# A change to a kernel

A Trainium2 kernel in raw Bass. Each change is traced through the code before it is run; then its result is given, and at the end why.

## The inputs

The reference program's inputs, by name, type and shape:

~~~text
x: float32 [32, 32, 256]
ctx_1024: float32 [32, 257, 256]
mask_BxSxS_ik0: int32 [32, 32, 32]
mask_BxS2_if0: int32 [32, 257]
L0_xattn_Wq1: float32 [256, 512]
L0_xattn_Wk1: float32 [256, 512]
L0_xattn_Wv1: float32 [256, 512]
L0_xattn_Wk2: float32 [256, 512]
L0_xattn_Wv2: float32 [256, 512]
L0_xattn_Wo: float32 [512, 256]
L0_xattn_bo: float32 [256]
L0_attn_Wq: float32 [256, 256]
L0_attn_bq: float32 [256]
L0_attn_Wk: float32 [256, 256]
L0_attn_bk: float32 [256]
L0_attn_Wv: float32 [256, 256]
L0_attn_bv: float32 [256]
L0_attn_Wg: float32 [256, 256]
L0_attn_bg: float32 [256]
L0_attn_gamma: float32 [16]
L0_ffn_gate_w: float32 [8, 256]
L0_ffn_gate_b: float32 [8]
L0_ffn_w1: float32 [8, 256, 1024]
L0_ffn_b1: float32 [8, 1024]
L0_ffn_w2: float32 [8, 1024, 256]
L0_ffn_b2: float32 [8, 256]
L0_ffn_sw1: float32 [256, 1024]
L0_ffn_sb1: float32 [1024]
L0_ffn_sw2: float32 [1024, 256]
L0_ffn_sb2: float32 [256]
L1_xattn_sa_w: float32 [6, 4, 256, 256]
L1_xattn_sa_b: float32 [6, 4, 256]
L1_xattn_ca_w: float32 [6, 4, 256, 256]
L1_xattn_ca_b: float32 [6, 4, 256]
L1_xattn_ln_g: float32 [6, 3, 256]
L1_xattn_ln_b: float32 [6, 3, 256]
L1_xattn_w1: float32 [6, 256, 1024]
L1_xattn_b1: float32 [6, 1024]
L1_xattn_w2: float32 [6, 1024, 256]
L1_xattn_b2: float32 [6, 256]
L1_attn_Wqkv: float32 [256, 768]
L1_attn_Wo: float32 [256, 256]
L1_attn_bo: float32 [256]
L1_ffn_g1: float32 [256]
L1_ffn_be1: float32 [256]
L1_ffn_mix_w: float32 [256, 256]
L1_ffn_mix_b: float32 [256]
L1_ffn_g2: float32 [256]
L1_ffn_be2: float32 [256]
L1_ffn_router_w: float32 [256, 8]
L1_ffn_w1: float32 [8, 256, 1024]
L1_ffn_b1: float32 [8, 1024]
L1_ffn_w2: float32 [8, 1024, 256]
L1_ffn_b2: float32 [8, 256]
L2_xattn_Wk: float32 [256, 256]
L2_xattn_bk: float32 [256]
L2_xattn_Wv: float32 [256, 256]
L2_xattn_bv: float32 [256]
L2_xattn_Wq: float32 [256, 256]
L2_xattn_bq: float32 [256]
L2_xattn_Woff: float32 [80, 256]
L2_xattn_boff: float32 [80]
L2_xattn_Wo: float32 [256, 256]
L2_xattn_bo: float32 [256]
L2_attn_proj_mat: float32 [16, 128]
L2_attn_Wq: float32 [256, 256]
L2_attn_bq: float32 [256]
L2_attn_Wk: float32 [256, 256]
L2_attn_bk: float32 [256]
L2_attn_Wv: float32 [256, 256]
L2_attn_bv: float32 [256]
L2_attn_Wo: float32 [256, 256]
L2_attn_bo: float32 [256]
L2_ffn_w_gate: int32 [768, 256]
L2_ffn_w_up: int32 [768, 256]
L2_ffn_w_down: int32 [256, 768]
L3_xattn_Wq: float32 [256, 256]
L3_xattn_bq: float32 [256]
L3_xattn_Wkv: float32 [512, 256]
L3_xattn_bkv: float32 [512]
L3_xattn_q_gamma: float32 [16]
L3_xattn_q_beta: float32 [16]
L3_xattn_k_gamma: float32 [16]
L3_xattn_k_beta: float32 [16]
L3_xattn_Wproj: float32 [256, 256]
L3_xattn_bproj: float32 [256]
L3_attn_a_logit: float32 [256]
L3_attn_W_dx: float32 [272, 256]
L3_attn_b_dx: float32 [256]
L3_attn_W_x: float32 [272, 256]
L3_attn_b_x: float32 [256]
L3_attn_W_gx: float32 [256, 256]
L3_attn_b_gx: float32 [256]
L3_attn_W_ga: float32 [256, 256]
L3_attn_b_ga: float32 [256]
L3_attn_W_o: float32 [256, 256]
L3_attn_b_o: float32 [256]
L3_ffn_Wq: float32 [256, 256]
L3_ffn_bq: float32 [256]
L3_ffn_Wk: float32 [256, 256]
L3_ffn_bk: float32 [256]
L3_ffn_Wv: float32 [256, 256]
L3_ffn_bv: float32 [256]
L3_ffn_Wp: float32 [256, 256]
L3_ffn_bp: float32 [256]
L3_ffn_Wr: float32 [15, 256]
L3_ffn_br: float32 [15]
L3_ffn_Ws: float32 [2, 256]
L3_ffn_bs: float32 [2]
L3_ffn_temperature: float32 [16, 1, 1]
L3_ffn_query_embedding: float32 [16, 1, 16]
~~~

## The kernel

This version passes the check below. Parts that the changes do not touch are left out, as marked.

~~~python
from contextlib import ExitStack
import numpy as np
import concourse.bass as bass
from concourse import mybir
F32 = mybir.dt.float32
I32 = mybir.dt.int32
ALU = mybir.AluOpType
ACT = mybir.ActivationFunctionType
AX = mybir.AxisListType
P = 128
NB = 32
LQ = 32
LK = 257
D = 256
DC = D // P
GB = P // LQ
NG = NB // GB
CT = GB * LK
VT = -(-CT // P)
# ... lines 20 to 22 left out
NL = 6
# ... lines 24 to 81 left out
    at, out = 0, {}
# ... lines 83 to 105 left out
def signals(st, nc, tag, names):
    made = {n: st.enter_context(nc.semaphore(f"{tag}_{n}")) for n in names.split()}
    return made, list(made.values())
def end_round(nc, handles):
    nums = sorted(h.num for h in handles)
    at = 0
# ... lines 112 to 116 left out
        at = end + 1
# ... lines 118 to 120 left out
    def link(ins, behind=0):
        count[0] += 1
        ins.then_inc(sem, 1)
        if count[0] > behind:
            eng.wait_ge(sem, count[0] - behind)
# ... lines 126 to 133 left out
def power(E, pool, s, n, out, x, add, exponent="minus_half"):
    pool.wait_ge(s["var_ready"], n + 1)
    E.nc.gpsimd.tensor_scalar(out, x, add, None, ALU.add).then_inc(s["added_eps"], 1)
# ... lines 137 to 140 left out
    E.nc.gpsimd.tensor_tensor(out, out, e, ALU.pow).then_inc(s["power_ready"], 1)
# ... lines 142 to 145 left out
    E.nc.all_engine_barrier(sem_only=True)
def send_for(E, name, pairs):
    if name not in E.loads:
        E.loads[name] = (E.st.enter_context(E.nc.semaphore(f"{name}_weights")), len(pairs))
# ... lines 150 to 153 left out
def fill(E, tag, pairs):
    nc = E.nc
    with ExitStack() as st:
        s, handles = signals(st, nc, tag + "_fill", "filled")
        with nc.Block(no_gpsimd_drain=True) as block:
            @block.vector
            def _(dve):
                for ap, value in pairs:
                    nc.vector.memset(ap, value).then_inc(s["filled"], 1)
                dve.wait_ge(s["filled"], len(pairs))
        end_round(nc, handles)
def joint_attention(E, tag, wq, wk, wv, wo, own_w, rows):
    nc, ps = E.nc, E.ps
# ... lines 167 to 171 left out
    SCORE, TURN, HEAD, JOB = 0, 2, 4, 5
    JB = 8 - JOB
    first = [("n", 0, "act"), ("q", 0, "dve"), ("k1", 0, "act")]
    for K in range(2):
        first += [("K", (K, m), "act") for m in range(M)] + [("V", (K, c), "dve") for c in range(2)] + [("rest", K, "dve")]
    order = {-1: [first]}
    for it in range(T + 2):
# ... lines 179 to 198 left out
        s, handles = signals(st, nc, tag, "n_ready job_done evac_dve evac_act scores_done max_ready exp_done transposed copied_dve copied_act "
                             "pv_done heads_ready turned attn_copied x_done ctx0 ctx1 zeroed dve_step var_ready added_eps power_ready")
        def sb(name, shape):
            return st.enter_context(nc.sbuf_tensor(f"{tag}_{name}", shape, F32))
        n_sb, stats, nT, ytmp = sb("n", [P, D]), sb("stats", [P, 9]), sb("nT", [P, DC, P]), sb("ytmp", [P, D])
        qT, KT = sb("qT", [P, 2, M, P]), sb("KT", [P, 2, GB, M, KS])
        V, rest = sb("V", [P, 3, 2, 8 * dh]), sb("rest", [P, 3, 8 * dh])
        probs, pT = sb("probs", [P, 2, 2, dh + KS]), sb("pT", [P, 2, 2, 3, P])
        negmax, sums, heads, attnT = sb("negmax", [P, 2, 2]), sb("sums", [P, 2, 2]), sb("heads", [P, 2, 2, dh]), sb("attnT", [P, 2, M, P])
# ... lines 208 to 364 left out
                    v.tensor_reduce(negmax[:, K % 2], ps[:, SCORE:SCORE + 2, 0:KS], AX.X, ALU.max, negate=True).then_inc(s["max_ready"], 1)
                def copy_transposed(K):
                    dve.wait_ge(s["transposed"], K + 1)
                    if K >= 2:
                        dve.wait_ge(s["pv_done"], K - 1)
                    v.tensor_copy(pT[:, K % 2, 1].rearrange("p c t -> p (c t)"), ps[:, TURN + 1, 0:3 * P]).then_inc(s["copied_dve"], 1)
# ... lines 371 to 436 left out
                def copy_transposed(K):
                    act.wait_ge(s["transposed"], K + 1)
                    if K >= 2:
                        act.wait_ge(s["pv_done"], K - 1)
                    nc.scalar.copy(pT[:, K % 2, 0].rearrange("p c t -> p (c t)"), ps[:, TURN, 0:3 * P]).then_inc(s["copied_act"], 1)
# ... lines 442 to 462 left out
    nc, ps = E.nc, E.ps
    U = DC * GB
    ROUND = 2
    KC = 3
    PV, JOB = 4, 5
# ... lines 468 to 482 left out
        s, handles = signals(st, nc, tag, "n_ready job_done evac_dve evac_act scores_done max_ready exp_done "
                             "transposed copied_dve copied_act pv_done pv_used heads_ready y_ready x_done spread_ready shares_done "
                             "ctx1 ctx0 dve_step act_step norm_sq logs rstd_ready keys_ready var_ready added_eps power_ready zeroed")
        def sb(name, shape):
            return st.enter_context(nc.sbuf_tensor(f"{tag}_{name}", shape, F32))
        n_sb, stats, nT, qT = sb("n", [P, D]), sb("stats", [P, 9]), sb("nT", [P, DC, P]), sb("qT", [P, DC, P])
        qblk = sb("qblk", [P, 2, DC, GB, 2 * LQ])
        KT, V = sb("KT", [P, 2, DC, CT]), sb("V", [P, 2, VT, D])
        probs, pT = sb("probs", [P, GB, 2, KC * P]), sb("pT", [P, 2, KC, 2 * P])
        negmax = sb("negmax", [P, 2, 2])
        blend, attnT, ytmp = sb("blend", [P, GB, LQ]), sb("attnT", [P, DC, P]), sb("ytmp", [P, D])
        totals, spread = sb("totals", [P, 2, 2, GB]), sb("spread", [P, 2, GB, LQ])
# ... lines 495 to 676 left out
                        v.tensor_reduce(negmax[:, K % 2], ps[:, 0:2, 0:LK], AX.X, ALU.max, negate=True).then_inc(s["max_ready"], 1)
# ... lines 678 to 682 left out
                            last = v.tensor_tensor(spread[:, t], E.c("pick").unsqueeze(1).to_broadcast([P, GB, LQ]), r[:, t].unsqueeze(2).to_broadcast([P, GB, LQ]), ALU.mult)
                        last.then_inc(s["spread_ready"], 1)
                    def copy_transposed(K):
                        dve.wait_ge(s["transposed"], K + 1)
                        if K >= 2:
                            dve.wait_ge(s["pv_done"], K - 1)
                        v.tensor_copy(pT[:, K % 2, :, P:2 * P], ps[:, 3, 0:KC * P].rearrange("p (c t) -> p c t", c=KC)).then_inc(s["copied_dve"], 1)
# ... lines 690 to 697 left out
                        link(v.tensor_scalar(blend[:], both[:, :, 0], E.c("pairmask")[:, 0:1], None, ALU.mult))
                        link(v.scalar_tensor_tensor(blend[:], both[:, :, 1], E.c("pairmask")[:, 1:2], blend[:], ALU.mult, ALU.add))
                        v.tensor_tensor(at, ps[:, PV, D:D + P].rearrange("p (j q) -> p j q", j=GB), blend[:], ALU.mult).then_inc(s["heads_ready"], 1)
# ... lines 701 to 795 left out
def self_attention(E, tag, w, rows, bq=None, bk=None, rope=None, unit_norm=False, query_scale=None,
                   decay=None, gate_bias=None, heads_gate=None, source=None, finish="residual"):
    nc, ps = E.nc, E.ps
# ... lines 799 to 802 left out
        s, handles = signals(st, nc, tag, "n_ready nT_psum nT_ready qk_psum qk_sb v_psum v_ready gate_ready rot_psum squared norm_psum "
                             "qblk_ready scores_done rows_ready shifted exp_done pT_ready pv_done pv_used heads_ready "
                             "attn_ready y_ready dve_step logs rstd_ready var_ready added_eps power_ready")
        def sb(name, shape):
            return st.enter_context(nc.sbuf_tensor(f"{tag}_{name}", [P, ROUND] + shape, F32))
        n_sb, stats, nT = sb("n", [D]), sb("stats", [9]), sb("nT", [DC, P])
        attnT = nT
        qk, v_sb, probs = sb("qk", [4, P]), sb("v", [GB, D]), sb("probs", [16, LQ])
        ytmp = v_sb[:, :, 0]
        tmp, big = sb("tmp", [4, P]), sb("sums", [16])
        pT = tmp.rearrange("p g a b -> p g (a b)")
# ... lines 814 to 816 left out
        own = st.enter_context(nc.sbuf_tensor(f"{tag}_own", [P, DC * GB, 2, LQ], F32))
# ... lines 818 to 954 left out
                        v.tensor_tensor(pr, S, big[:, gi].unsqueeze(2).to_broadcast([P, 16, LQ]), ALU.subtract).then_inc(s["shifted"], 1)
# ... lines 956 to 969 left out
                        v.tensor_reduce(attnT[:, gi].rearrange("p c (j q) -> p (c j) q", q=LQ), own[:].rearrange("p a h q -> p a q h"), AX.X, ALU.add).then_inc(s["heads_ready"], 1)
# ... lines 971 to 989 left out
                            v.tensor_copy(lg[:, 32:49], lg[:, 0:17]).then_inc(s["shifted"], 1)
# ... lines 991 to 1057 left out
def feature_major(E, tag, nT, pre=None, gating=None, extra_bias=None, route=None):
    nc, ps = E.nc, E.ps
    with ExitStack() as st:
        s, handles = signals(st, nc, tag, "n_ready nT_psum nT_ready n1T_psum n1T_ready mix_done logits_done act_in act_out comb_ready combT_psum "
                             "combT_ready b2_done chosen ranked placed dve_step var_ready added_eps power_ready")
# ... lines 1063 to 1067 left out
        if gating:
            gw, gb, kind, comb, b2 = gating
            sc, eq, one1, one2, both, t8, where = (st.enter_context(nc.sbuf_tensor(f"{tag}_{n}", [P, NG, NE], F32)) for n in ("sc", "eq", "one1", "one2", "both", "t8", "where"))
# ... lines 1071 to 1243 left out
def mlp_block(E, s, bufs, nT, steps, chunks, func, glu=False, loads=(), norm=None):
    nc, ps = E.nc, E.ps
# ... lines 1246 to 1330 left out
                    link(v.tensor_tensor(h, h, row("b2"), ALU.add))
# ... lines 1332 to 1357 left out
MLP_SIGNALS = "up_done hid_ready sil_ready down_done added load_a load_b dve_step var_ready added_eps power_ready"
# ... lines 1359 to 1362 left out
    sb = lambda name, shape, dt=F32: st.enter_context(E.nc.sbuf_tensor(f"{tag}_{name}", [P] + shape, dt))
# ... lines 1364 to 1367 left out
def sparse_mixture(E, tag, w12, b1, r, func, nT, shared=None):
# ... lines 1369 to 1373 left out
    WB = len(halves)
    with ExitStack() as st:
        s, handles = signals(st, nc, tag, "rows_0 rows_1 w1_0 w1_1 w1_2 w2_0 w2_1 w2_2 xT_psum xT_ready up_done hid_ready down_done y_ready y_stored_0 y_stored_1 dve_step added")
        def sb(name, shape):
            return st.enter_context(nc.sbuf_tensor(f"{tag}_{name}", [P] + shape, F32))
# ... lines 1379 to 1381 left out
        with nc.Block(no_gpsimd_drain=True) as block:
# ... lines 1383 to 1411 left out
            def _(pe):
                mm, tr = nc.tensor.matmul, nc.tensor.transpose
# ... lines 1414 to 1459 left out
            def _(act):
                for n in range(N):
                    if n >= 2:
                        act.wait_ge(s["down_done"], n - 1)
                    for h in range(2):
                        act.wait_ge(s["up_done"], 2 * n + h + 1)
                        for i in range(4):
                            m = 4 * h + i
                            bias = E.cols[:, r.shared_b1 + m:r.shared_b1 + m + 1] if n < T else b1_sb[:, (n - T) % WB, m:m + 1]
# ... lines 1469 to 1506 left out
                        nc.gpsimd.indirect_dma_start(picked[:, k, g], None, E.sorted_out.rearrange("b p d -> (b p) d"), bass.IndirectOffsetOnAxis(ap=r.place[:, k, g:g + 1], axis=0)).then_inc(r.gathered[g], 16)
# ... lines 1508 to 1516 stand in the diff
        return ("V", i, "dve")
    UNIT_JOBS = [
        [("S0", None, "act"), k_job(0), v_job(0), k_job(1), v_job(1)],
        [("n", None, "act"), ("S1q", None, "dve"), k_job(2), ("S1k", None, "act"), k_job(3)],
        [("q", None, "act"), k_job(4), ("Y", None, "dve")],
# ... lines 1522 to 1531 stand in the diff
    ca_wq, ca_wk, ca_wv, ca_wo = four(E.wA)
    dm_w1, dm_w2 = E.wB[:, 0:2 * FF].rearrange("p (c n) -> p c n", c=DC), E.wB[:, 2 * FF:4 * FF].rearrange("p (c n) -> p c n", c=FC)
    sa_qblk = E.wA[:, 2048:4096].rearrange("p (c h n) -> p c h n", c=DC, h=8)
# ... lines 1535 to 1549 stand in the diff
        floor = sb("floor", [1])
# ... lines 1551 to 1557 stand in the diff
            return (dst, layer_of(name, layer).rearrange("l a (c p) n -> (l p) a c n", p=P)[:, i])
        def cols_from(name, layer, lo, hi, dst):
            return (dst, layer_of(name, layer).rearrange("l p n -> (l p) n")[:, lo:hi])
        def rows_from(name, layer, lo, hi, dst):
            return (dst, layer_of(name, layer)[:, lo:hi].rearrange("l r d -> l (r d)").partition_broadcast(P).rearrange("p l (r d) -> p (l r) d", d=D))
        def loads_of(layer):
            return {
                "w_sa_qk": [weight_from("sa_w", layer, 0, sa_wq), weight_from("sa_w", layer, 1, sa_wk), cols_from("sa_cols", layer, 0, 4, sa_cols[:])],
                "w_sa_v": [weight_from("sa_w", layer, 2, sa_wv)],
# ... lines 1567 to 1573 stand in the diff
                         cols_from("mlp_cols", layer, 0, 8, dm_cols[:]), rows_from("mlp_rows", layer, 0, 3, E.rB[:, 0:3])],
# ... lines 1575 to 1581 stand in the diff
            first_ca = next(i for i, p in enumerate(steps) if p["ca"] is not None)
            c1, c2 = (1, 2) if carry else (0, 0)
            jobs, at = [], {}
# ... lines 1585 to 1591 stand in the diff
                e = jobs[n][4]
                return "evac_" + e, sum(j[4] == e for j in jobs[:n + 1])
# ... lines 1594 to 1600 left out
            def need(eng, name, n):
                if n > 0:
                    eng.wait_ge(s[name], n)
            def need_evacuated(eng, step, kind, arg=None):
                eng.wait_ge(s[evac_count(at[step, kind, arg])[0]], evac_count(at[step, kind, arg])[1])
            def ca_unit(it):
                if it < 0:
                    return (it, 7, (it % U) // GB, it % GB) if carry and it >= -2 else None
                if it >= N * U or steps[it // U]["ca"] is None:
                    return None
                return it - first_ca * U, steps[it // U]["ca"], it % U // GB, it % GB
# ... lines 1612 to 1634 left out
            with nc.Block(no_gpsimd_drain=True) as blk:
                @blk.sync
                def _(sp):
                    def send(name):
                        for dst, src in loads[name]:
                            sp.dma_start(dst, src).then_inc(s[name], 16)
                    for step, parts in enumerate(steps):
# ... lines 1642 to 1648 stand in the diff
                            send("w_ca_o")
                            sp.wait_ge(s["h_dm"], 1)
                            send("w_dm")
                        if step == step5 and "w_sa_qk" in loads:
# ... lines 1653 to 1655 left out
                            sp.wait_ge(s["job_done"], at[step, "S2", None] + 1)
                            send("w_sa_v")
                            sp.wait_ge(s["h_sa"], order_of("sa", step))
                            send("w_sa_o")
                        if step == step6 and "w_ca_q" in loads:
                            need_evacuated(sp, step, "q")
# ... lines 1662 to 1668 stand in the diff
                    for par in range(2):
                        need(sp, f"ctx{par}", 16 * ctx_count(par, N))
                @blk.tensor
                def _(pe):
                    mm, tr = nc.tensor.matmul, nc.tensor.transpose
                    def job(n, step, u, kind, arg, engine):
                        o = ps[:, RING + n % RB]
                        tile = steps[step][PART[kind]]
                        if n >= RB:
                            pe.wait_ge(s[evac_count(n - RB)[0]], evac_count(n - RB)[1])
# ... lines 1679 to 1695 left out
                        elif kind == "K":
                            m, j = arg
                            if arg == (0, 0):
                                need(pe, f"ctx{tile % 2}", 16 * ctx_count(tile % 2, step))
                                need_weights(pe, "w_ca_k", step, step7)
# ... lines 1701 to 1711 stand in the diff
                            for c in range(DC):
                                last = mm(o[:, 0:D], attnT[:, c], ca_wo[:, c], start=c == 0, stop=c == DC - 1)
# ... lines 1714 to 1723 left out
                        elif kind == "S6":
                            need_evacuated(pe, step, "S2")
                            pe.wait_ge(s["pT_ready"], order_of("sa", step))
# ... lines 1727 to 1748 left out
                        last.then_inc(s["job_done"], 1)
                    def scores(it, k, tile, cc, j):
# ... lines 1751 to 1754 left out
                        for r in (0, 2, 1, 3):
                            rows, half = slice(32 * r, 32 * (r + 1)), slice(64 * (r % 2), 64 * (r % 2 + 1))
                            last = mm(ps[half, r // 2, 0:LK], qblk[rows, tile % 2, cc, j], KT[rows, tile % 2, cc, j * LK:(j + 1) * LK], start=True, stop=True)
                        last.then_inc(s["scores_done"], 1)
                    def transposes(k, tile, cc, j):
                        need(pe, "exp_done", 2 * (k + 1))
                        need(pe, "copied_dve", k + c1)
# ... lines 1762 to 1784 stand in the diff
                            scores(it, *ca_unit(it))
                        if ca_unit(it - 1):
# ... lines 1787 to 1792 left out
                def _(dve):
# ... lines 1794 to 1796 left out
                    def norm_statistics(o, kind, n, tile):
                        y = ytmp[kind][:]
                        v.tensor_tensor(y, o[:, 0:D], LN_ROWS[kind][:, 0], ALU.add).then_inc(s["evac_dve"], 1)
                        dve.wait_ge(s["evac_dve"], evac_count(n)[1])
                        link(v.tensor_tensor(y, y, E.h[:, tile], ALU.add))
                        link(v.bn_stats(stats[kind][:, 0:6], y))
                        v.bn_aggr(stats[kind][:, 6:8], stats[kind][:, 0:6]).then_inc(s["var_ready"], 1)
                        norms[0] += 1
                        return norms[0]
                    def norm_apply(kind, count, tile):
                        y = ytmp[kind][:]
                        dve.wait_ge(s["power_ready"], count)
# ... lines 1809 to 1812 left out
                    def take(n, step, u, kind, arg, engine):
# ... lines 1814 to 1817 left out
                        dve.wait_ge(s["job_done"], n + 1)
                        if kind == "S1q":
                            for m in range(DC):
                                last = v.scalar_tensor_tensor(
# ... lines 1822 to 1829 stand in the diff
                            last = v.transpose(sa_sc[:].rearrange("p h k -> p (h k)"), o)
                        elif kind == "S6":
                            both = o.rearrange("p (c j h q) -> p c j h q", c=DC, j=GB, h=2)
# ... lines 1833 to 1841 left out
                        last.then_inc(s["evac_dve"], 1)
                    def maxima(k, tile, cc, j):
                        dve.wait_ge(s["scores_done"], k + 1)
                        v.tensor_reduce(negmax[:, k % 2], ps[:, 0:2, 0:LK], AX.X, ALU.max, negate=True).then_inc(s["max_ready"], 1)
# ... lines 1846 to 1866 stand in the diff
                            last = v.tensor_tensor(
                                qblk[:, steps[step]["prep"] % 2, m].rearrange("p j (h q) -> p j h q", h=2), qT[:, m].rearrange("p (j q) -> p j q", j=GB).unsqueeze(2).to_broadcast([P, GB, 2, LQ]),
                                E.c("qmask32").unsqueeze(1).unsqueeze(3).to_broadcast([P, GB, 2, LQ]), ALU.mult)
                        last.then_inc(s["qblk_ready"], 1)
                    def self_shift(step):
# ... lines 1872 to 1875 left out
                        v.tensor_tensor(sa_sc[:], sa_sc[:], sa_max[:].unsqueeze(2).to_broadcast([P, 16, LQ]), ALU.subtract).then_inc(s["shifted"], 1)
                    def self_shares(step):
                        dve.wait_ge(s["soft_done"], order_of("sa", step))
# ... lines 1879 to 1881 left out
                        v.transpose(sa_pT[:], sa_sc[:].rearrange("p h k -> p (h k)")).then_inc(s["pT_ready"], 1)
                    for it in range(N * U):
                        step, u = it // U, it % U
                        if ca_unit(it):
                            maxima(*ca_unit(it))
                        if ca_unit(it - 1):
                            copy_transposed(*ca_unit(it - 1))
                        for a in jobs_in(it):
                            take(*a)
                        if ca_unit(it - 1):
                            if (it - 1) % GB == GB - 1:
# ... lines 1893 to 1898 stand in the diff
                            self_shift(step)
# ... lines 1900 to 1913 left out
                def _(act):
                    a = nc.scalar.activation
                    def take(n, step, u, kind, arg, engine):
# ... lines 1917 to 1920 left out
                        act.wait_ge(s["job_done"], n + 1)
# ... lines 1922 to 1924 left out
                        elif kind == "K":
                            m, j = arg
                            last = a(KT[:, tile % 2, m, j * LK:(j + 1) * LK], o[:, 0:LK], ACT.Identity, bias=ca_bk[:, m:m + 1])
# ... lines 1928 to 1933 stand in the diff
                        else:
                            for i in range(4):
                                m = 4 * arg + i
                                last = a(hid[:, m], o[:, i * P:(i + 1) * P], ACT.Relu, bias=dm_cols[:, m:m + 1])
# ... lines 1938 to 1952 stand in the diff
                            exponentials(*ca_unit(it))
# ... lines 1954 to 1957 left out
                        if steps[step]["sa"] is not None and u == 3:
                            act.wait_ge(s["shifted"], order_of("sa", step))
                            a(sa_sc[:], sa_sc[:], ACT.Exp).then_inc(s["soft_done"], 1)
            end_round(nc, handles)
        def parts(ca=None, out=None, dm=None, prep=None, sa=None):
# ... lines 1963 to 1968 left out
def decoder(E, A):
    nc = E.nc
    with ExitStack() as st:
        s, handles = signals(st, nc, "dec", "ints dve_step var_ready added_eps power_ready")
        ints = st.enter_context(nc.sbuf_tensor("mask_ints", [P, NG, LQ], I32))
        masked = st.enter_context(nc.sbuf_tensor("mask_zero", [P, NG, LQ], I32))
        stats = st.enter_context(nc.sbuf_tensor("dec_stats", [P, NG, 9], F32))
        with nc.Block(no_gpsimd_drain=True) as block:
            @block.sync
            def _(sp):
                sp.dma_start(ints[:], A["mask_BxSxS_ik0"].rearrange("b q k -> (b q) k").rearrange("(g p) k -> p g k", p=P)).then_inc(s["ints"], 16)
# ... lines 1980 to 2000 left out
def prepare_decay(E, gamma_sb, decay):
    nc = E.nc
    with ExitStack() as st:
        s, handles = signals(st, nc, "decay", "sig act_step neg")
# ... lines 2005 to 2015 left out
def prepare_centred(E, raw, centred, bias_in, bias_out):
    nc, ps = E.nc, E.ps
    with ExitStack() as st:
        s, handles = signals(st, nc, "cent", "done copied")
# ... lines 2020 to 2039 left out
NS = NK * LQ
def sampled_attention(E, A, pack, bo):
    nc, ps = E.nc, E.ps
    T = NB
    PAIR, BACK, RING = 2, 4, 6
# ... lines 2045 to 2052 left out
    first = [("n", 0, "act"), ("q", 0, "dve"), ("off", 0, "dve"), ("own", None, "dve")] + [("KV", (K, c), "act") for K in range(2) for c in range(2)]
# ... lines 2054 to 2075 left out
    with ExitStack() as st:
        s, handles = signals(st, nc, "l2x", "mask_loaded n_ready job_done evac_dve evac_act abs_done hats skv_done skv_copied prod_done exp_done p_ready "
                             "edge_distance pb_done mult_done attn_ready x_done summed diag edges ctx_ready ix_ready stored ctx_back scored "
                             "b0 b1 b2 ctx0 ctx1 ctx2 ctx3 last at0 at1 dve_step pool_step var_ready added_eps power_ready")
        def sb(name, shape, dt=F32):
            return st.enter_context(nc.sbuf_tensor(f"l2x_{name}", shape, dt))
# ... lines 2082 to 2089 left out
        KV = sb("KV", [P, NKV, 2, 512])
# ... lines 2091 to 2483 left out
def fourier_attention(E, w, rows, bq, bk, proj):
# ... lines 2485 to 2491 left out
    with ExitStack() as st:
        s, handles = signals(st, nc, "four", "n_ready nT_psum nT_ready qk_psum qk_ready v_psum v_ready p_done turns_ready rounded frac_ready sin_ready abs_ready cos_ready "
                             "scores_done masked o_done o_ready oT_psum oT_ready y_ready x_done dve_step var_ready added_eps power_ready")
        def sb(name, shape):
            return st.enter_context(nc.sbuf_tensor(f"four_{name}", [P] + shape, F32))
# ... lines 2497 to 2662 left out
def gated_mlp(E, w_ints, up, down):
    nc = E.nc
    HC = HID // P
    with ExitStack() as st:
        s, handles = signals(st, nc, "glu", MLP_SIGNALS)
        t, pre = signals(st, nc, "deq", "scaled")
        nT = st.enter_context(nc.sbuf_tensor("glu_nT", [P, DC, NG * P], F32))
# ... lines 2670 to 2682 left out
def gated_recurrence(E, w, rows):
# ... lines 2684 to 2687 left out
    with ExitStack() as st:
        def sb(name, shape):
            return st.enter_context(nc.sbuf_tensor(f"rec_{name}", [P] + shape, F32))
        nT = sb("nT", [DC, NG * P])
        feature_major(E, "rect", nT)
        s, handles = signals(st, nc, "rec", "expit rest_ready root_ready xh_psum xh_ready gates_psum gates_ready scan_done y_ready x_done dve_step var_ready added_eps power_ready")
# ... lines 2694 to 2696 left out
        with nc.Block(no_gpsimd_drain=True) as block:
# ... lines 2698 to 2748 left out
            def _(dve):
# ... lines 2750 to 2753 left out
                v.tensor_scalar(keep[:], keep[:], -1.0, 1.0, ALU.mult, ALU.add).then_inc(s["var_ready"], 1)
                dve.wait_ge(s["power_ready"], 1)
# ... lines 2756 to 2783 left out
def prepare_softplus(E, out):
    nc = E.nc
    with ExitStack() as st:
        s, handles = signals(st, nc, "sp", "abs exp ln dve_step")
        a = st.enter_context(nc.sbuf_tensor("sp_a", [P, DC], F32))
        with nc.Block(no_gpsimd_drain=True) as block:
# ... lines 2790 to 2798 left out
            def _(act):
                act.wait_ge(s["abs"], 1)
                nc.scalar.activation(a[:], a[:], ACT.Exp, scale=-1.0).then_inc(s["exp"], 1)
                act.wait_ge(s["exp"], 1)
                nc.scalar.activation(a[:], a[:], ACT.Ln, bias=E.c("one")).then_inc(s["ln"], 1)
        end_round(nc, handles)
def build(nc, A, only=None):
    with ExitStack() as st:
        def sb(name, shape, dt=F32):
            return st.enter_context(nc.sbuf_tensor(name, shape, dt))
# ... lines 2809 to 2816 left out
        E.rA, E.rB, E.rC = (sb(f"rows_{k}", [P, ROW, D]) for k in "abc")
        const, cols, small, short = sb("const", [P, CONST_W]), sb("cols", [P, COL_W]), sb("small", [P, SMALL_W]), sb("short", [P, SHORT_W])
# ... lines 2819 to 2824 stand in the diff
        E.col = lambda n: cols[:, COL_AT[n][0]:sum(COL_AT[n])]
        E.small = lambda n: small[:, SMALL_AT[n][0]:sum(SMALL_AT[n])].rearrange("p (c n) -> p c n", c=DC)
# ... lines 2827 to 2850 left out
        E.positions = nc.dram_tensor("positions", (2, NG, GB, 16 * NK * LQ), F32).ap()
# ... lines 2852 to 2858 stand in the diff
        send_for(E, "L0x", L0x + [(L0x_wo, chunked(A["L0_xattn_Wo"]))] + rows(E.rA, 0, ["L0_xattn_bo"]))
        send_for(E, "L0a", L0a + rows(E.rC, 0, ["L0_attn_bv"]))
        await_weights(E, "first")
# ... lines 2862 to 2873 left out
        if run(2):
            with nc.sbuf_tensor("l0f_nT", [P, DC, NG * P], F32) as nT, ExitStack() as own:
# ... lines 2876 to 2887 left out
        if run(5):
            with nc.sbuf_tensor("l1f_nT", [P, DC, NG * P], F32) as nT, ExitStack() as own:
# ... lines 2890 to 2922 left out
        if run(11):
            with nc.sbuf_tensor("softplus", [P, DC], F32) as sp:
# ... lines 2925 to 2929 left out
def arrays_of(inputs):
    a = {k: np.asarray(v) for k, v in inputs.items()}
    f = lambda x: np.ascontiguousarray(x)
    def columns(v):
        return np.asarray(v).reshape(-1, P).T
# ... lines 2935 to 2946 left out
    out = {
# ... lines 2948 to 2961 left out
        "L0_b1": a["L0_ffn_b1"].reshape(NE, FC, P).transpose(0, 2, 1),
        "L1_b1": a["L1_ffn_b1"].reshape(NE, FC, P).transpose(0, 2, 1),
# ... lines 2964 to 2970 stand in the diff
        "mlp_rows": np.stack([a["L1_xattn_b2"], g[:, 2], b[:, 2]], 1),
# ... lines 2972 to 2987 left out
def kernel(**inputs):
# ... lines 2989 to 2992 left out
    A = {k: nc.dram_tensor(f"in_{k}", v.shape, mybir.dt.from_np(v.dtype), kind="ExternalInput").ap() for k, v in arrays.items()}
    A["out"] = nc.dram_tensor("out", (NB * LQ, D), F32, kind="ExternalOutput").ap()
# ... lines 2995 to 2997 left out
~~~

## The check

Each version is built for the chip and then run in the instruction-level simulator with its race detector on. The run must end, and the outputs must be finite and agree with the reference within bounds. A version can fail by a data race, a semaphore race, a deadlock, NaN or inf, wrong values, a read of memory that it has not written, or a refusal by the build. The simulator fills memory that was never written with NaN and refuses most reads of bytes that still belong to an earlier tile.

## Change 1, to the kernel above

~~~diff
--- before.py
+++ after.py
@@ -1508,9 +1508,10 @@
         end_round(nc, handles + [r.scattered] + r.gathered)
 def decoder_layers(E, A, masked):
     nc, ps = E.nc, E.ps
-    KC = 3
+    KC = 2
+    VC = GB * KC
     U = DC * GB
-    PV, RING, RB = 4, 5, 3
+    TURN, PV, RING, RB = 2, 3, 4, 4
     def k_job(i):
         return ("K", (i // GB, i % GB), "act")
     def v_job(i):
@@ -1522,10 +1523,10 @@
         [("S3", None, "dve"), k_job(5), v_job(2), k_job(6)],
         [("D0", None, "act"), v_job(3), v_job(4), v_job(5)],
         [("S2", None, "dve"), ("D1", 0, "act"), k_job(7), v_job(6)],
-        [("S6", None, "dve"), ("D2", 1, "act"), v_job(7), v_job(8)],
+        [("S6", None, "dve"), ("D2", 1, "act"), v_job(7), ("X", None, "act")],
         [("S7", None, "dve"), ("D3", None, "dve")],
     ]
-    PART = {"n": "prep", "q": "prep", "K": "prep", "V": "prep", "Y": "out", "S0": "sa", "S1q": "sa", "S1k": "sa", "S2": "sa", "S3": "sa", "S6": "sa", "S7": "sa",
+    PART = {"n": "prep", "X": "prep", "q": "prep", "K": "prep", "V": "prep", "Y": "out", "S0": "sa", "S1q": "sa", "S1k": "sa", "S2": "sa", "S3": "sa", "S6": "sa", "S7": "sa",
             "D0": "dm", "D1": "dm", "D2": "dm", "D3": "dm"}
     four = lambda w: [w[:, i * 512:(i + 1) * 512].rearrange("p (c n) -> p c n", c=DC) for i in range(4)]
     sa_wq, sa_wk, sa_wv, sa_wo = four(E.wC)
@@ -1535,15 +1536,16 @@
     LN_ROWS = {"ca": E.rA[:, 1:4], "sa": E.rC[:, 0:3], "dm": E.rB[:, 0:3]}
     with ExitStack() as st:
         s, handles = signals(st, nc, "layers", "job_done evac_dve evac_act scores_done max_ready exp_done transposed copied_dve copied_act pv_done heads_ready "
-                             "spread_ready shares_done shifted soft_done pT_ready qblk_ready h_sa h_ca h_dm var_ready added_eps power_ready dve_step "
+                             "spread_ready shares_done shifted last_moved soft_done pT_ready qblk_ready h_sa h_ca h_dm var_ready added_eps power_ready dve_step "
                              "ctx0 ctx1 w_sa_qk w_sa_v w_sa_o w_ca_q w_ca_k w_ca_v w_ca_o w_dm")
         def sb(name, shape):
             return st.enter_context(nc.sbuf_tensor(f"layers_{name}", [P] + shape, F32))
         nT, qT, qblk = sb("nT", [DC, P]), sb("qT", [DC, P]), sb("qblk", [2, DC, GB, 2 * LQ])
-        KT, V = sb("KT", [2, DC, CT]), sb("V", [2, VT, D])
-        probs, pT = sb("probs", [GB, 2, KC * P]), sb("pT", [2, KC, 2 * P])
-        negmax, totals, spread = sb("negmax", [2, 2]), sb("totals", [2, 2, GB]), sb("spread", [2, GB, LQ])
-        blend, attnT = sb("blend", [GB, LQ]), sb("attnT", [DC, P])
+        KT, V = sb("KT", [2, DC, CT]), sb("V", [2, VC, D])
+        probs, pT = sb("probs", [DC, GB, 2, LK]), sb("pT", [2, KC, 2 * P])
+        negmax, totals, spread = sb("negmax", [2, 2]), sb("totals", [2, 2, GB]), sb("spread", [2, 2, GB, LQ])
+        blend, attnT = sb("blend", [2, GB, LQ]), sb("attnT", [DC, P])
+        rates, last_v = sb("rates", [2, 2, GB]), sb("last_v", [2, DC, NB])
         sa_nT, sa_k, sa_v = sb("sa_nT", [DC, P]), sb("sa_k", [DC, P]), sb("sa_v", [GB, D])
         sa_sc, sa_pT, sa_attnT = sb("sa_sc", [16, LQ]), sb("sa_pT", [16 * LQ]), sb("sa_attnT", [DC, P])
         sa_blend, sa_max, sa_sum = sb("sa_blend", [DC, GB, LQ]), sb("sa_max", [16]), sb("sa_sum", [16])
@@ -1551,7 +1553,7 @@
         dm_nT, hid = sb("dm_nT", [DC, P]), sb("hid", [FC, P])
         ytmp = {k: sb(f"y_{k}", [D]) for k in ("ca", "sa", "dm")}
         stats = {k: sb(f"stats_{k}", [9]) for k in ("ca", "sa", "dm")}
-        sa_cols, sa_bv, ca_bq, ca_bk, dm_cols = sb("sa_cols", [4]), sb("sa_bv", [2]), sb("ca_bq", [2]), sb("ca_bk", [2]), sb("dm_cols", [8])
+        sa_cols, sa_bv, ca_bq, ca_bk, ca_bv, dm_cols = sb("sa_cols", [4]), sb("sa_bv", [2]), sb("ca_bq", [2]), sb("ca_bk", [2]), sb("ca_bv", [2]), sb("dm_cols", [8])
         def layer_of(name, layer):
             return A[name][bass.ds(layer, 1)]
         def weight_from(name, layer, i, dst):
@@ -1567,7 +1569,7 @@
                 "w_sa_o": [weight_from("sa_w", layer, 3, sa_wo), cols_from("sa_cols", layer, 4, 6, sa_bv[:]), rows_from("sa_rows", layer, 1, 4, E.rC[:, 0:3])],
                 "w_ca_q": [weight_from("ca_w", layer, 0, ca_wq), cols_from("ca_cols", layer, 0, 2, ca_bq[:])],
                 "w_ca_k": [weight_from("ca_w", layer, 1, ca_wk), cols_from("ca_cols", layer, 2, 4, ca_bk[:])],
-                "w_ca_v": [weight_from("ca_w", layer, 2, ca_wv), rows_from("ca_rows", layer, 0, 1, E.rA[:, 0:1])],
+                "w_ca_v": [weight_from("ca_w", layer, 2, ca_wv), cols_from("ca_cols", layer, 4, 6, ca_bv[:]), rows_from("ca_rows", layer, 0, 1, E.rA[:, 0:1])],
                 "w_ca_o": [weight_from("ca_w", layer, 3, ca_wo), rows_from("ca_rows", layer, 1, 4, E.rA[:, 1:4])],
                 "w_dm": [(dm_w1, layer_of("L1_xattn_w1", layer).rearrange("a (c p) n -> (a p) c n", p=P)),
                          (dm_w2, layer_of("L1_xattn_w2", layer).rearrange("a (c p) n -> (a p) c n", p=P)),
@@ -1575,7 +1577,7 @@
             }
         first_loads = loads_of(0)
         send_for(E, "layer0", [pair for group in first_loads.values() for pair in group])
-        fill(E, "layers", [(probs[:], 0.0), (floor[:], -10000.0), (V[:, 0, VT - 1], 0.0), (V[:, 1, VT - 1], 0.0)])
+        fill(E, "layers", [(floor[:], -10000.0)])
         await_weights(E, "layer0")
         def layer_block(layer, steps, carry, last):
             N = len(steps)
@@ -1585,7 +1587,7 @@
             for step, parts in enumerate(steps):
                 for u in range(U):
                     for kind, arg, engine in UNIT_JOBS[u]:
-                        if parts[PART[kind]] is not None:
+                        if parts[PART[kind]] is not None and (kind != "X" or parts["prep"] == 0):
                             at[step, kind, arg] = len(jobs)
                             jobs.append((step, u, kind, arg, engine))
             def evac_count(n):
@@ -1642,7 +1644,7 @@
                         if step in ctx_loads:
                             tile = ctx_loads[step]
                             if step and steps[step - 1]["prep"] is not None:
-                                sp.wait_ge(s["job_done"], at[step - 1, "V", VT - 1] + 1)
+                                sp.wait_ge(s["job_done"], at[step - 1, "V", VC - 1] + 1)
                             sp.dma_start(E.ctx[:, tile % 2], A["ctx"][tile]).then_inc(s[f"ctx{tile % 2}"], 16)
                         if step == 0 and carry:
                             sp.wait_ge(s["h_ca"], 1)
@@ -1662,7 +1664,7 @@
                             send("w_ca_q")
                             need_evacuated(sp, step, "K", (DC - 1, GB - 1))
                             send("w_ca_k")
-                            need_evacuated(sp, step, "V", VT - 1)
+                            need_evacuated(sp, step, "V", VC - 1)
                             send("w_ca_v")
                     for name in loads:
                         sp.wait_ge(s[name], 16 * len(loads[name]))
@@ -1701,11 +1703,15 @@
                             for c in range(DC):
                                 last = mm(o[:, 0:LK], ca_wk[:, c, m * P:(m + 1) * P], E.ctx[:, tile % 2, c, j * LK:(j + 1) * LK], start=c == 0, stop=c == DC - 1)
                         elif kind == "V":
-                            w = min(P, CT - arg * P)
+                            first = arg // KC * LK + 1 + arg % KC * P
                             if arg == 0:
                                 need_weights(pe, "w_ca_v", step, step7)
                             for c in range(DC):
-                                last = mm(o[0:w, 0:D], E.ctx[:, tile % 2, c, arg * P:arg * P + w], ca_wv[:, c], start=c == 0, stop=c == DC - 1)
+                                last = mm(o[:, 0:D], E.ctx[:, tile % 2, c, first:first + P], ca_wv[:, c], start=c == 0, stop=c == DC - 1)
+                        elif kind == "X":
+                            for m in range(DC):
+                                for c in range(DC):
+                                    last = mm(o[:, m * NB:(m + 1) * NB], ca_wv[:, c, m * P:(m + 1) * P], E.last[:, c], start=c == 0, stop=c == DC - 1)
                         elif kind == "Y":
                             need(pe, "heads_ready", DC * g_of(step) + c1)
                             need_weights(pe, "w_ca_o", step, 1)
@@ -1762,23 +1768,23 @@
                         need(pe, "copied_act", k + c1)
                         for t in range(2):
                             for c in range(KC):
-                                last = tr(ps[:, 2 + t, c * P:(c + 1) * P], probs[:, j, t, c * P:(c + 1) * P], E.c("ident"))
+                                last = tr(ps[:, TURN, (KC * t + c) * P:(KC * t + c + 1) * P], probs[:, cc, j, t, 1 + c * P:1 + (c + 1) * P], E.c("ident"))
                         last.then_inc(s["transposed"], 1)
                     def values(k, tile, cc, j):
                         need(pe, "copied_dve", k + 1 + c1)
                         need(pe, "copied_act", k + 1 + c1)
                         if j == 0:
                             need(pe, "heads_ready", k // GB + c1)
-                            if cc == 0 and k >= 0 and (k // U + first_ca - 1, "V", VT - 1) in at:
-                                need_evacuated(pe, k // U + first_ca - 1, "V", VT - 1)
+                            if cc == 0 and k >= 0 and (k // U + first_ca - 1, "V", VC - 1) in at:
+                                need_evacuated(pe, k // U + first_ca - 1, "V", VC - 1)
                         for c in range(KC):
                             for i in range(4):
-                                last = mm(ps[32 * i:32 * (i + 1), PV, j * 64:(j + 1) * 64], V[:, tile % 2, 2 * j + c, cc * P + 32 * i:cc * P + 32 * (i + 1)], pT[:, k % 2, c, 64 * i:64 * (i + 1)], start=c == 0, stop=c == KC - 1)
+                                last = mm(ps[32 * i:32 * (i + 1), PV, j * 64:(j + 1) * 64], V[:, tile % 2, KC * j + c, cc * P + 32 * i:cc * P + 32 * (i + 1)], pT[:, k % 2, c, 64 * i:64 * (i + 1)], start=c == 0, stop=c == KC - 1)
                         last.then_inc(s["pv_done"], 1)
                         if j == GB - 1:
                             pe.wait_ge(s["spread_ready"], k // GB + 1 + c1)
                             for t in range(2):
-                                last = mm(ps[64 * t:64 * (t + 1), PV, D:D + P], E.c("headcol"), spread[:, t].rearrange("p j q -> p (j q)"), start=True, stop=True)
+                                last = mm(ps[64 * t:64 * (t + 1), PV, D:2 * D], E.c("headcol"), spread[:, t].rearrange("p s j q -> p (s j q)"), start=True, stop=True)
                             last.then_inc(s["shares_done"], 1)
                     for it in range(N * U):
                         if ca_unit(it):
@@ -1822,8 +1828,7 @@
                                     sa_qblk[:, m], o[:, m * P:(m + 1) * P].unsqueeze(1).to_broadcast([P, 8, P]),
                                     sa_cols[:, m:m + 1], E.c("qmask8").unsqueeze(2).to_broadcast([P, 8, P]), ALU.add, ALU.mult)
                         elif kind == "V":
-                            w = min(P, CT - arg * P)
-                            last = v.tensor_tensor(V[0:w, tile % 2, arg], o[0:w, 0:D], E.rA[0:w, 0], ALU.add)
+                            last = v.tensor_tensor(V[:, tile % 2, arg], o[:, 0:D], E.rA[:, 0], ALU.add)
                         elif kind == "S2":
                             last = v.tensor_tensor(sa_v[:], o[:, 0:D].unsqueeze(1).to_broadcast([P, GB, D]), E.c("rowmask").unsqueeze(2).to_broadcast([P, GB, D]), ALU.mult)
                         elif kind == "S3":
@@ -1846,21 +1851,23 @@
                     def copy_transposed(k, tile, cc, j):
                         dve.wait_ge(s["transposed"], k + 1 + c1)
                         need(dve, "pv_done", k - 1 + c2)
-                        v.tensor_copy(pT[:, k % 2, :, P:2 * P], ps[:, 3, 0:KC * P].rearrange("p (c t) -> p c t", c=KC)).then_inc(s["copied_dve"], 1)
+                        v.tensor_copy(pT[:, k % 2, :, P:2 * P], ps[:, TURN, KC * P:2 * KC * P].rearrange("p (c t) -> p c t", c=KC)).then_inc(s["copied_dve"], 1)
                     def reciprocals(k, tile, cc, j):
                         need(dve, "exp_done", 2 * (k + 1))
-                        r = totals[:, cc]
-                        link(v.reciprocal(r, r))
-                        for t in range(2):
-                            last = v.tensor_tensor(spread[:, t], E.c("pick").unsqueeze(1).to_broadcast([P, GB, LQ]), r[:, t].unsqueeze(2).to_broadcast([P, GB, LQ]), ALU.mult)
-                        last.then_inc(s["spread_ready"], 1)
+                        link(v.reciprocal(rates[:, :, 0], totals[:, cc]))
+                        link(v.tensor_tensor(rates[:, :, 1], rates[:, :, 0], probs[:, cc, :, :, 0].rearrange("p j t -> p t j"), ALU.mult))
+                        v.tensor_tensor(spread[:].rearrange("p t s j q -> p (t s j) q"), E.c("pick").unsqueeze(1).to_broadcast([P, 4 * GB, LQ]),
+                                        rates[:].rearrange("p t s j -> p (t s j)").unsqueeze(2).to_broadcast([P, 4 * GB, LQ]), ALU.mult).then_inc(s["spread_ready"], 1)
                     def own_heads(k, tile, cc, j):
                         dve.wait_ge(s["pv_done"], k + 1 + c2)
                         dve.wait_ge(s["shares_done"], k // GB + 1 + c1)
                         both = ps[:, PV, 0:2 * P].rearrange("p (j h q) -> p j h q", j=GB, h=2)
-                        link(v.tensor_scalar(blend[:], both[:, :, 0], E.c("pairmask")[:, 0:1], None, ALU.mult))
-                        link(v.scalar_tensor_tensor(blend[:], both[:, :, 1], E.c("pairmask")[:, 1:2], blend[:], ALU.mult, ALU.add))
-                        v.tensor_tensor(attnT[:, cc].rearrange("p (j q) -> p j q", j=GB), ps[:, PV, D:D + P].rearrange("p (j q) -> p j q", j=GB), blend[:], ALU.mult).then_inc(s["heads_ready"], 1)
+                        own, last_share = blend[:, 0], blend[:, 1]
+                        link(v.tensor_scalar(own, both[:, :, 0], E.c("pairmask")[:, 0:1], None, ALU.mult))
+                        v.tensor_tensor(last_share, ps[:, PV, D + P:2 * D].rearrange("p (j q) -> p j q", j=GB), last_v[:, 0, cc, GB * tile:GB * (tile + 1)].unsqueeze(2).to_broadcast([P, GB, LQ]), ALU.mult)
+                        link(v.scalar_tensor_tensor(own, both[:, :, 1], E.c("pairmask")[:, 1:2], own, ALU.mult, ALU.add))
+                        link(v.tensor_tensor(own, ps[:, PV, D:D + P].rearrange("p (j q) -> p j q", j=GB), own, ALU.mult))
+                        v.tensor_tensor(attnT[:, cc].rearrange("p (j q) -> p j q", j=GB), own, last_share, ALU.add).then_inc(s["heads_ready"], 1)
                     def own_queries(step):
                         need_evacuated(dve, step, "q")
                         for m in range(DC):
@@ -1893,6 +1900,11 @@
                                 reciprocals(*ca_unit(it - 1))
                         if ca_unit(it - 2) and (it - 2) % GB == GB - 1:
                             own_heads(*ca_unit(it - 2))
+                        if it == first_ca * U + 2:
+                            if not carry:
+                                need_evacuated(dve, first_ca - 1, "X")
+                            v.tensor_copy(last_v[:, 0], last_v[:, 1]).then_inc(s["last_moved"], 1)
+                            dve.wait_ge(s["last_moved"], 1)
                         if steps[step]["prep"] is not None and u == 2:
                             own_queries(step)
                         if steps[step]["sa"] is not None and u == 3:
@@ -1928,6 +1940,11 @@
                         elif kind == "q":
                             for m in range(DC):
                                 last = a(qT[:, m], o[:, m * P:(m + 1) * P], ACT.Identity, bias=ca_bq[:, m:m + 1])
+                        elif kind == "X":
+                            if carry:
+                                act.wait_ge(s["last_moved"], 1)
+                            for m in range(DC):
+                                last = a(last_v[:, 1, m], o[:, m * NB:(m + 1) * NB], ACT.Identity, bias=ca_bv[:, m:m + 1])
                         elif kind == "S1k":
                             for m in range(DC):
                                 last = a(sa_k[:, m], o[:, m * P:(m + 1) * P], ACT.Identity, bias=sa_cols[:, 2 + m:3 + m])
@@ -1938,15 +1955,15 @@
                         last.then_inc(s["evac_act"], 1)
                     def exponentials(k, tile, cc, j):
                         act.wait_ge(s["max_ready"], k + 1)
-                        need(act, "transposed", k - GB + 1 + c1)
+                        need(act, "transposed", k - U + 1 + c1)
                         if j == 0:
                             need(act, "spread_ready", k // GB - 1 + c1)
                         for t in range(2):
-                            a(probs[:, j, t, j:j + LK], ps[:, t, 0:LK], ACT.Exp, bias=negmax[:, k % 2, t:t + 1], accum_out=totals[:, cc, t, j:j + 1]).then_inc(s["exp_done"], 1)
+                            a(probs[:, cc, j, t], ps[:, t, 0:LK], ACT.Exp, bias=negmax[:, k % 2, t:t + 1], accum_out=totals[:, cc, t, j:j + 1]).then_inc(s["exp_done"], 1)
                     def copy_transposed(k, tile, cc, j):
                         act.wait_ge(s["transposed"], k + 1 + c1)
                         need(act, "pv_done", k - 1 + c2)
-                        nc.scalar.copy(pT[:, k % 2, :, 0:P], ps[:, 2, 0:KC * P].rearrange("p (c t) -> p c t", c=KC)).then_inc(s["copied_act"], 1)
+                        nc.scalar.copy(pT[:, k % 2, :, 0:P], ps[:, TURN, 0:KC * P].rearrange("p (c t) -> p c t", c=KC)).then_inc(s["copied_act"], 1)
                     for it in range(N * U):
                         step, u = it // U, it % U
                         if ca_unit(it):
@@ -2819,6 +2836,7 @@
         b2 = sb("expert_b2", [NE, 2, D])
         gamma_sb, decay = sb("gamma", [P, 16]), sb("decay", [P, 16, LQ])
         comb = sb("comb", [P, NG, NE])
+        E.last = sb("last_keys", [P, DC, NB])
         proj = sb("proj", [P, 8, P])
         E.cols = cols
         E.c = lambda n: const[:, CONST_AT[n][0]:sum(CONST_AT[n])]
@@ -2852,7 +2870,7 @@
         fill(E, "proj", [(proj[:], 0.0), (E.h[:], 0.0)])
         send_for(E, "rows_zero", [(E.sorted_rows[b], E.h[:, 0]) for b in range(NBLK)])
         first = [(const[:], A["const"]), (E.x[:], A["x"].rearrange("(g p) d -> p g d", p=P)), (cols[:], A["cols"]), (small[:], A["small"]),
-                 (short[:], A["short"].partition_broadcast(P)), (E.ctx[:, 0], A["ctx"][0]), (b2[:], A["expert_b2"])]
+                 (short[:], A["short"].partition_broadcast(P)), (E.ctx[:, 0], A["ctx"][0]), (E.last[:], A["ctx_last"]), (b2[:], A["expert_b2"])]
         first += [(gamma_sb[:], A["gamma"].partition_broadcast(P))]
         first += [(proj[16 * h:16 * h + 16, h], A["L2_attn_proj_mat"]) for h in range(8)]
         send_for(E, "first", first)
@@ -2964,7 +2982,7 @@
         "sa_w": again(a["L1_xattn_sa_w"]),
         "ca_w": a["L1_xattn_ca_w"],
         "sa_cols": np.stack([columns(a["L1_xattn_sa_b"][i, 0:3]) for i in range(NL)]),
-        "ca_cols": np.stack([columns(a["L1_xattn_ca_b"][i, 0:2]) for i in range(NL)]),
+        "ca_cols": np.stack([columns(a["L1_xattn_ca_b"][i, 0:3]) for i in range(NL)]),
         "mlp_cols": np.stack([columns(a["L1_xattn_b1"][i]) for i in range(NL)]),
         "sa_rows": again(np.stack([a["L1_xattn_sa_b"][:, 2], a["L1_xattn_sa_b"][:, 3], g[:, 0], b[:, 0]], 1)),
         "ca_rows": np.stack([a["L1_xattn_ca_b"][:, 2], a["L1_xattn_ca_b"][:, 3], g[:, 1], b[:, 1]], 1),
~~~

### Trace

1. Hunks in diff order.
 - Constants: `KC` 3→2, new `VC = 8`; banks become `TURN` 2, `PV` 3, `RING` 4, `RB` 4.
 - Jobs: `v_job(8)` replaced by `("X", None, "act")`, part `prep`, kept only where `prep == 0`.
 - Buffers: new `rates`, `last_v`, `ca_bv`, `E.last`; reshaped `V`, `probs`, `pT`, `spread`, `blend`; and a new semaphore, `last_moved`.
 - Loads: `ca_bv` from `ca_cols` 4:6; the `probs` and `V` fills go.
 - SP: the last V index becomes `VC - 1`.
 - PE: V jobs take 128 tokens from `first`; X added; transposes go to one bank; shares are 256 wide.
 - DVE: V add, `copy_transposed`, `reciprocals`, `own_heads`, move of `last_v`.
 - ACT: X evacuation, exponentials' wait, copy from `TURN`.
 - Inputs: `ctx_last` load, three columns in `ca_cols`.

2. Banks. Scores use 0 and 1, turning 2, PV 3, and `ps[:, RING + n % RB]` uses 4..7, so all eight are distinct. Job 4 returns to bank 4 after `evac_count(n - RB)`, that is after job 0 is evacuated. PV uses columns 0..255 for values and `D:2 * D` = 256..511 for shares, exactly 512 fp32. The transposes cover (2t+c)*128, ending at 512, one bank. Sizes close.

3. V jobs. Is every token covered? With `first = arg // KC * LK + 1 + arg % KC * P`, arg 0 gives 1..128, arg 1 gives 129..256, arg 2 starts at 258, arg 7 gives 900..1027, and CT = 1028. Token 0 of each batch item goes through X. All eight indices are in `UNIT_JOBS`. `V[:, tile % 2, arg]` is written on all partitions, so dropping the fill exposes nothing; `values` reads `KC * j + c` = 0..7.

4. `probs`. The exponential writes all 257 columns of [cc, j, t]; PE reads 1..256 and DVE column 0, so the zero fill is no longer needed. Can unit k overwrite an unread slot? The slot repeats after U = 8 units, and ACT needs `transposed` at `k - U + 1 + c1`. k = 8 without carry needs 1. With carry, k = 7 needs 1, the transpose of unit -1, same slot. For column 0, ACT at j = 0 needs `spread_ready` at `k // GB - 1 + c1`: k = 8 needs 1, and k = 4 with carry needs 1, the carried group. Both uses are ordered.

5. `reciprocals`. `rates[:, :, 0]` and `totals[:, cc]` are [P,2,4]; the probability column rearranges to [P,2,4]; the spread output is [P,16,32] and both broadcasts have 16. The two intermediate operations are linked. Is `spread` overwritten while PE reads it? Reciprocals run at it = 4 and 8; `own_heads` at it = 5 waits on `shares_done`. Ordered.

6. `own_heads`. `last_share` is unlinked but the final add reads it. Two later `link` calls wait for later DVE instructions; the Trainium skill (PSUM page) calls the VectorE queue strict FIFO, and waiting for a later completion stands behind this one. Each operation has one PSUM input. `blend` has two slots, so `own` and `last_share` are apart. Shares for s = 0 are columns 256..383 and for s = 1 are 384..511, as read.

7. X and `last_v`. PE makes two 32-column outputs in a ring bank; the first closes before the second starts, so the second start loses nothing. ACT writes `last_v[:, 1]` with the V bias, columns 4:6 of the widened array. Without carry, DVE waits for X of step `first_ca - 1` and copies to slot 0 at unit 2, before the first `own_heads` at local unit 5. With carry and `first_ca` = 0, the old tile's `own_heads` runs at it = 1 and the copy at it = 2. ACT's later X waits for `last_moved`, which DVE raises early, so no cycle follows. A late X in a block without carry follows a `max_ready` raised after the move.

8. Weight reuse. Could `ca_bv` be reloaded before X reads it? `w_ca_v` is sent after evacuation of the late V job; in the block without carry, PE's ring wait on the early X's evacuation comes well before that job. PE waits for the whole `w_ca_v` group before X, so ACT's read through `job_done` is ordered too.

9. Space. In fp32 words per partition: `probs` +1040, `V` -512, `pT` -512, `spread` +256, `blend` +128, `rates` +16, `last_v` +128, `ca_bv` +2, `E.last` +64; net +610, about 2.4 KiB. The total cannot be formed. `A["ctx_last"]` and its token order lie in left-out lines and cannot be decided.

10. Turning bank. Before, ACT read `ps[:, 2, ...]` and DVE read `ps[:, 3, ...]`. Now DVE reads `ps[:, TURN, KC * P:2 * KC * P]` and ACT reads `ps[:, TURN, 0:KC * P]`, both bank 2 and all four quadrants. Does anything order them? Each waits `transposed` at `k + 1 + c1` and `pv_done` at `k - 1 + c2`. DVE raises `copied_dve`, ACT raises `copied_act`, and the printed code has only PE waiting on those. For k = 0 both are released by the same increment.

11. Can program position separate them? In a middle trip, DVE does maxima of unit it and then copies unit it-1, while ACT is first held by `max_ready` and runs two exponentials. That tends to spread them in time but creates no edge: ACT waits for the maxima, not the following DVE copy. After the final unit no exponentials precede ACT's copy, so both can start directly on the last `transposed`. Disjoint columns do not help: the Trainium skill on PSUM says a ScalarE read together with a VectorE read of one bank and quadrant raises a collision and can return wrong data.

12. PE's side of that bank closes: its next transposes wait for both copies at `k + c1`. The same discipline covers PV through `heads_ready`, leaving the two reads as the one unordered pair.

13. Forecast: arithmetic, slot reuse and the X handover close. The unordered ACT and DVE reads of bank 2 remain and occur for every unit, so a PSUM bank conflict is expected first. The residual doubt is whether the detector counts two reads as a conflict.

Verdict before the run: it fails with a data race (chance of passing: 44 in 100).

### Result

The version failed with a data race.

~~~text
PsumBankConflict: PSUM bank conflict (core 0): Activation READ(banks) and the earlier DVE READ(banks) both use PSUM bank 2, partitions 0-31, and nothing orders them: the earlier instruction is DVE instruction #630 and engine Activation is only synchronized with DVE instructions through #629.
Prior Instruction I-11059 : DVE TensorCopy wait:S[layers_transposed]>=1 out=[dt.float32@layers_pT_set+128:[[1024, 128], [256, 2], [1, 128]]] in=[dt.float32@banks_set+1280:[[4096, 128], [1, 256]]]  update:S[layers_copied_dve]++1
Current Instruction I-12435 : ACT TensorCopy wait:S[layers_transposed]>=1 out=[dt.float32@layers_pT_set:[[1024, 128], [256, 2], [1, 128]]] in=[dt.float32@banks_set+1024:[[4096, 128], [1, 256]]]  update:S[layers_copied_act]++1
~~~

## Trying a fix

Step 10 already found this fault. The message's DVE TensorCopy #630 and the ACT TensorCopy both wait for `transposed` >= 1 and both read PSUM bank 2, `TURN`. Activation is synchronized with DVE only through #629. ACT has to wait for `copied_dve` of the same unit; the DVE copy needs nothing from ACT's copy.

~~~diff
--- before.py
+++ after.py
@@ -1964,4 +1964,5 @@
                         act.wait_ge(s["transposed"], k + 1 + c1)
                         need(act, "pv_done", k - 1 + c2)
+                        act.wait_ge(s["copied_dve"], k + 1 + c1)
                         nc.scalar.copy(pT[:, k % 2, :, 0:P], ps[:, TURN, 0:KC * P].rearrange("p (c t) -> p c t", c=KC)).then_inc(s["copied_act"], 1)
                     for it in range(N * U):
~~~

The wait counts exactly the DVE copy of the same unit, also for carried unit -1, so the two reads become ordered; PE's wait on both copies already orders the next transposes. A cycle is the new risk, but between its maxima and this copy DVE waits only for PE counts that ACT awaits too. `ctx_last` and later faults hidden by the first remain open doubts; a pass is still likelier. Chance of passing: 77 in 100.

The patched version passed the check.

The run confirms that one ACT wait on the same unit's `copied_dve` orders the two reads and brings no deadlock; the patched version was not run on a chip. The patch cures the fault and keeps the shared `TURN` bank and the ring of four. It gives up the overlap of the two copies. "ACT has to wait" is too strong: one engine could make both copies of a unit instead.

## Why change 1 failed

The deciding rule is in the PSUM page of the Trainium skill: two engines may not access one bank and quadrant at once, reads against reads and disjoint columns included. Before the change the split between banks 2 and 3 protected these lines. That page measured wrong read data and error 1004 on trn2, so a chip run can be harmed whenever the copies overlap.

The trace in hindsight. Step 10 decided it. Step 11 rightly saw that the maxima wait is no edge to the copy after it.

False: step 1, "three columns in `ca_cols`". `0:3` takes three bias vectors of 256, so six columns at P = 128; step 7's 4:6 is consistent with that. Step 6's "Each operation has one PSUM input" is also not exact: the final add of `own` and `last_share` has none, so the true statement is at most one.

Recounted and right: 2,440 bytes net growth, `first` = 900 for arg 7, the `probs` waits.

The first result settles step 13's doubt: two reads count. The pass of the patched version bears out step 12, in that no second unordered pair was reported. Step 6 rested on FIFO as completion order, which the words "strict FIFO" do not quite state. Step 3's token 0 and step 9 rested on the left-out `ctx_last` and on a total that could not be formed; the pass supports both.

To carry over. When a change packs two PSUM banks into one, list every engine that touches the merged bank. For each pair of accesses from different engines to the same 32-partition quadrant, look for an order, by a direct wait or through a chain of waits, two readers of disjoint columns included. A semaphore that only a third engine awaits does not by itself order the two readers.
